# A change to a kernel

A Trainium2 kernel in raw Bass. Each change is traced through the code before it is run; then its result is given, and at the end why.

## The inputs

From the reference program:

~~~python
kernel_name = 'mk_decoder_preln_d4_seqx_r4_181b19'
~~~

The reference program's inputs, by name, type and shape:

~~~text
x: float32 [2, 512, 256]
ctx_1024: float32 [2, 1024, 256]
fside_BxSxS2_0: float32 [2, 512, 1024]
mask_BxS2_if1: int32 [2, 1024]
mask_BxSxS2_ik1: int32 [2, 512, 1024]
L0_attn_ln1_w: float32 [256]
L0_attn_ln1_b: float32 [256]
L0_attn_conv_w: float32 [256, 1, 4]
L0_attn_conv_b: float32 [256]
L0_attn_qk_w: float32 [256, 256]
L0_attn_v_w: float32 [256, 256]
L0_attn_g_w: float32 [256, 256]
L0_attn_g_b: float32 [256]
L0_attn_o_w: float32 [256, 256]
L0_attn_onorm_w: float32 [256]
L0_attn_onorm_b: float32 [256]
L0_attn_gamma_attn: float32 [16, 1, 1]
L0_attn_ln2_w: float32 [256]
L0_attn_ln2_b: float32 [256]
L0_attn_gate_w: float32 [1024, 256]
L0_attn_up_w: float32 [1024, 256]
L0_attn_down_w: float32 [256, 1024]
L0_attn_gamma1: float32 [256]
L0_attn_gamma2: float32 [256]
L0_ffn_A: float32 [6, 100, 16]
L0_ffn_B: float32 [6, 16, 256]
L0_ffn_w_gate: float32 [256, 6]
L0_ffn_wt_w: float32 [256, 256]
L0_ffn_wt_b: float32 [256]
L0_ffn_wd_w: float32 [256, 256]
L0_ffn_wd_b: float32 [256]
L0_ffn_scale: float32 [1]
L1_attn_time_mix_k: float32 [256]
L1_attn_time_mix_v: float32 [256]
L1_attn_time_mix_r: float32 [256]
L1_attn_W_k: float32 [256, 256]
L1_attn_W_v: float32 [256, 256]
L1_attn_W_r: float32 [256, 256]
L1_attn_W_o: float32 [256, 256]
L1_attn_time_decay: float32 [256]
L1_attn_time_first: float32 [256]
L1_xattn_W0: float32 [256, 256]
L1_xattn_W1: float32 [256, 256]
L1_ffn_w1: float32 [1024, 256]
L1_ffn_b1: float32 [1024]
L1_ffn_w2: float32 [256, 1024]
L1_ffn_b2: float32 [256]
L2_attn_w_qkv: float32 [3072, 256]
L2_attn_w_proj: float32 [256, 1024]
L2_attn_b_proj: float32 [256]
L2_xattn_wq_k: float32 [256, 256]
L2_xattn_wq_b: float32 [256]
L2_xattn_wk_k: float32 [256, 256]
L2_xattn_wk_b: float32 [256]
L2_xattn_wv_k: float32 [256, 256]
L2_xattn_wv_b: float32 [256]
L2_xattn_wo_k: float32 [256, 256]
L2_xattn_wo_b: float32 [256]
L2_ffn_Win: float32 [256, 64]
L2_ffn_bin_: float32 [64]
L2_ffn_W1: float32 [64, 16]
L2_ffn_b1: float32 [64, 16]
L2_ffn_W2: float32 [64, 16]
L2_ffn_b2: float32 [64]
L2_ffn_Wout: float32 [64, 256]
L2_ffn_bout: float32 [256]
L3_attn_W_attn: float32 [256, 768]
L3_attn_b_attn: float32 [768]
L3_attn_W_proj: float32 [256, 256]
L3_attn_b_proj: float32 [256]
L3_attn_temperature: float32 [1]
L3_xattn_Wq: float32 [1024, 256]
L3_xattn_bq: float32 [1024]
L3_xattn_Wk: float32 [1024, 256]
L3_xattn_bk: float32 [1024]
L3_xattn_Wv: float32 [1024, 256]
L3_xattn_bv: float32 [1024]
L3_xattn_Wo: float32 [256, 1024]
L3_xattn_bo: float32 [256]
L3_ffn_W1: float32 [1024, 256]
L3_ffn_b1: float32 [1024]
L3_ffn_W2: float32 [256, 1024]
L3_ffn_b2: float32 [256]
~~~

## The kernel

This version passes the check below. Parts that the changes do not touch are left out, as marked.

~~~python
from contextlib import ExitStack
import concourse.bass as bass
import concourse.mybir as mybir
import numpy as np
from concourse.alu_op_type import AluOpType as OP
ACT = mybir.ActivationFunctionType
AX = mybir.AxisListType
F32 = mybir.dt.float32
BF16 = mybir.dt.bfloat16
I32 = mybir.dt.int32
I16 = mybir.dt.int16
F32R = mybir.dt.float32r
B, S, D, S2 = 2, 512, 256, 1024
NT = B * S
P = 128
K = 1024
DC = D // P
FF = 1024
FC = FF // P
H = 16
# ... lines 21 to 49 left out
MHA = {
    "L2_attn": dict(groups=8, rows=64, dh=64),
    "L2_xattn": dict(dh=16),
    "L3_attn": dict(dh=16),
    "L3_xattn": dict(groups=8, rows=64, dh=64),
}
class Line:
    def __init__(self, sem, step):
        self.sem, self.step, self.n = sem, step, 0
class Signal:
    def __init__(self, line):
        self.line, self.base = line, line.n
    def __call__(self, n):
        return self.line.sem, self.base + n * self.line.step
    def up(self):
        self.line.n += self.line.step
        return self.line.sem, self.line.step
def view(t, off, *dims):
    n = int(np.prod(dims))
    ap = t[:, off:off + n]
    if len(dims) == 1:
        return ap
    names = "abcd"[:len(dims)]
    pat = "p (" + " ".join(names) + ") -> p " + " ".join(names)
    return ap.rearrange(pat, **{k: v for k, v in zip(names[1:], dims[1:])})
# ... lines 75 to 81 stand in the diff
        self.lines = {e: [Line(ctx.enter_context(nc.semaphore(f"{e}_{i}")), 16 if e == "dma" else 1)
                          for i in range(n)] for e, n in self.LINES.items()}
        self.turn = dict.fromkeys(self.LINES, 0)
        self.stage_end = Signal(Line(ctx.enter_context(nc.semaphore("stage_end")), 1))
        self.stages = 0
        self.ahead = {}
        self.address = {}
        def sb(name, cols, dt=F32):
            self.address[name] = -(-nc.sbuf_base // 32) * 32
            return ctx.enter_context(nc.sbuf_tensor(name, [P, cols], dt))
        self.X = view(sb("resid", DC * NT), 0, DC, NT)
        self.Hn = view(sb("normed", DC * NT), 0, DC, NT)
        self.ctxK = view(sb("ctx_keys", 16 * D), 0, 16, D)
        self.ctxT = view(sb("ctx_feat", DC * B * S2), 0, DC, B * S2)
        self.WA = sb("arena_a", 8192)
        self.WB = sb("arena_b", 8192)
        self.wst = [sb("head_weights", 3 * DC * P + P + 8), sb("head_weights_2", 3 * DC * P + P + 8)]
        self.extra = sb("extra", 2048)
        self.vec = sb("vecs", NVEC)
        self.one = sb("mean_matrix", P)
        self.iden = sb("identity", P)
        self.small = sb("small", 256)
        norm = sb("norm_parts", 3 * S)
        self.sq, self.tmp = view(norm, 0, DC, S), view(norm, 2 * S, S)
        const = sb("constants", 3)
        self.eps, self.ln15, self.e9 = (const[:, j:j + 1] for j in range(3))
        self.spare = sb("spare", 3840)
        self.ps = ctx.enter_context(nc.psum_tensor("ps", [P, 4096], F32))
    def signals(self, engine, n):
        lines = self.lines[engine]
        out = []
        for _ in range(n):
            out.append(Signal(lines[self.turn[engine] % len(lines)]))
            self.turn[engine] += 1
        return out
    def rounded(self, name, over, off, cols):
        return self.nc.alloc_sbuf_tensor_at(name, [P, cols], F32R, offset=self.address[over] + 4 * off)
    def slot(self, i):
        return self.ps[:, i * 1024:(i + 1) * 1024]
    def bank(self, i):
        return self.ps[:, i * S:(i + 1) * S]
    def beat(self, bank, n, of=None):
        ib = (of or self.iden)[:, :].bitcast(BF16)
        for _ in range(n):
# ... lines 126 to 131 stand in the diff
    def col(self, name, c=0):
        return self.vec[:, VCOL[name] + c:VCOL[name] + c + 1]
    def load_context(self, sp):
        sp.dma_start(self.ctxT, self.a["ctxT"].rearrange("(c p) t -> p c t", p=P)).then_inc(*self.ctx_in.up())
        sp.dma_start(self.ctxK, self.a["ctx_keys"].rearrange("(k p) d -> p k d", p=P)).then_inc(*self.ctx_in.up())
# ... lines 137 to 142 left out
        for e in (self.pe, self.dve, self.act, self.pool, self.sp):
            e.wait_ge(*self.stage_end(4 * self.stages))
class Norm:
    def __init__(self, k, src, dst, bank, sq, tmp, w=None, b=None, put=None, spare=None):
# ... lines 147 to 155 stand in the diff
            pe.wait_ge(*w)
        for c in range(DC):
            mm = pe.matmul(self.bank[n], self.k.one[:, :], self.src[n][:, c, :], start=c == 0, stop=c == 1)
        mm.then_inc(*self.mean_done.up())
    def centre(self, dve, n):
        dve.wait_ge(*self.mean_done(n + 1))
        for c in range(DC):
            op = dve.tensor_tensor(self.dst[n][:, c, :], self.src[n][:, c, :], self.bank[n], OP.subtract)
        op.then_inc(*self.centred.up())
    def square(self, act, n):
        act.wait_ge(*self.centred(n + 1))
        if n and self.shared:
            act.wait_ge(*self.var_done(n))
        act.activation(self.sq[n], self.dst[n], ACT.Square).then_inc(*self.squared.up())
    def var(self, pe, n, beats=0):
        self.k.beat(self.spare, beats)
# ... lines 172 to 174 left out
        mm.then_inc(*self.var_done.up())
    def root(self, act, n):
        act.wait_ge(*self.var_done(n + 1))
        if n and self.shared:
            act.wait_ge(*self.out(n))
        act.activation(self.tmp[n], self.bank[n], ACT.Ln, bias=self.k.eps).then_inc(*self.logged.up())
        act.wait_ge(*self.logged(n + 1))
        act.activation(self.tmp[n], self.tmp[n], ACT.Exp, scale=-0.5).then_inc(*self.rooted.up())
# ... lines 183 to 188 stand in the diff
                op = dve.tensor_tensor(final, dst[:, c, :], self.tmp[n], OP.mult)
                if c == 0:
                    op.then_inc(*self.scaled.up())
                continue
            dve.tensor_tensor(dst[:, c, :], dst[:, c, :], self.tmp[n], OP.mult).then_inc(*self.scaled.up())
# ... lines 194 to 199 stand in the diff
        if self.early < 1:
            self.mean(pe, 0)
        if self.early < 2:
            self.var(pe, 0, beats=9)
# ... lines 204 to 229 left out
def group(pe, ps, wT, src, kts, m, waits=()):
# ... lines 231 to 237 left out
def l0_attn(k):
    a, A, Bt, w = k.a, k.WA, k.WB, k.work
    W = {n: view(A, i * 512, 2, 256) for i, n in enumerate(("qk", "v", "g", "o"))}
# ... lines 241 to 246 left out
    tmp = [at(b, 7 * K, S) for b in range(B)]
# ... lines 248 to 261 left out
    Hn = k.halves(k.Hn)
    ln1, nxt = k.ln, k.next
    if nxt:
        nxt.early, nxt.second = 2, True
    bank = lambda *i: [k.bank(j) for j in i]
    ln1.sq, ln1.tmp, ln1.shared = sq, tmp, False
# ... lines 268 to 271 left out
    qk, sumsq, v_, g_, o_, gated, upped, downed = k.signals("pe", 8)
    k_out, k_sq, v_out, inverse, n_log, n_inv, g_out, o_out, silu, twice, widened = k.signals("act", 11)
    ratio, spread = k.signals("dve", 2)
    tap, decay, floored, khat, state, kr_done, decayed, memory, x2_done, hidden, resid = k.signals("dve", 11)
# ... lines 276 to 464 left out
    def widen(act, b):
        act.wait_ge(*spread(b + 1))
        for c in range(DC):
            act.activation(hpad[:, c, b, 3:], r3[b][:, c, :], ACT.Identity, scale=k.col("L0_attn_ln1_w", c),
                           bias=k.col("L0_attn_ln1_b", c)).then_inc(*widened.up())
    def keys(act, b):
        ps = k.ps[:, 4 * S:6 * S].rearrange("p (c s) -> p c s", c=DC)
# ... lines 472 to 702 left out
        raw, high, low = (view(t, 0, DC, FF)[:, :, j * 2 * P:(j + 1) * 2 * P] for t in (W_raw[which], W_high[which], W_low[which]))
# ... lines 704 to 711 left out
    ln, nxt = k.ln, k.next
    if nxt:
        nxt.early, nxt.second = 2, True
    scored, mixed = k.signals("pe", 2)
    (gelu,) = k.signals("act", 1)
    (resid,) = k.signals("dve", 1)
# ... lines 718 to 783 left out
    (loaded,) = k.signals("dma", 1)
    k.ahead["l0_ffn"] = loaded
    a, Bt, n = k.a, k.WB, E_ * L_
    for dst, src in ((view(Bt, 0, n)[0:R_, :], a["l0f_AT"]), (view(Bt, 600, E_, D)[0:R_], a["l0f_B"]),
                     (view(Bt, 2200, 2, n + E_)[:, :, n:n + E_], a["l0f_gate"]), (view(Bt, 3500, 2, D), a["l0f_wt"]),
                     (view(Bt, 4100, 2, D), a["l0f_wd"]), (view(Bt, 5000, E_), a["rank"]),
                     (view(Bt, 4700, D), a["l0f_wtb"].partition_broadcast(P))):
        sp.dma_start(dst, src).then_inc(*loaded.up())
def l0_ffn(k):
# ... lines 793 to 798 left out
    PT = view(w, 3 * K, E_, NT)
    prob = [view(w, 9 * K + 1024 * j, n) for j in range(2)]
# ... lines 801 to 807 left out
    ln, nxt = k.ln, k.next
    if nxt:
        nxt.early, nxt.second = 2, True
    l0_ffn_loads(k, k.sp)
    loaded = k.ahead["l0_ffn"]
    token, value, logit, turn, delta, down = k.signals("pe", 6)
    exped, turned, grown, logged = k.signals("act", 4)
    token_out, value_out, pick, weighed, z_done, bias_done, guard, resid = k.signals("dve", 8)
# ... lines 816 to 951 left out
        ps, s = k.slot(2 + it % 2), sm[it % 2]
# ... lines 953 to 1008 left out
    (loaded,) = k.signals("dma", 1)
# ... lines 1010 to 1014 left out
    rest, earlier, now = k.signals("pool", 3)
# ... lines 1016 to 1023 left out
        W, before = view(k.WA, 6144 + q * 512, 2, 256), view(k.extra, q * 512, 2, 256)
# ... lines 1025 to 1028 left out
        W = view(k.WA, 6144 + q * 512, 2, 256)
# ... lines 1030 to 1035 left out
    W = {n: view(A, 6144 + i * 512, 2, 256) for i, n in enumerate(("k", "v", "r", "o"))}
    before = {n: view(k.extra, i * 512, 2, 256) for i, n in enumerate("kvr")}
    at = lambda o: [view(w, (8 * b + o) * K, DC, S) for b in range(B)]
    mx, so, sc = at(0), at(1), at(2)
    kk, sp, sn, v, lr = at(3), at(4), at(5), at(6), at(7)
# ... lines 1041 to 1044 left out
    Hn = k.halves(k.Hn)
    ps = lambda i: k.ps[:, i * S:(i + 2) * S].rearrange("p (c s) -> p c s", c=DC)
    K_BANK, V_BANK, R_BANK = (0, 2), 6, 4
    ln, nxt = k.ln, k.next
    if nxt:
        nxt.early, nxt.second = 2, True
# ... lines 1051 to 1053 left out
    parts = ContextParts(k)
    k_, v_, r_, o_ = k.signals("pe", 4)
    k_out, uk_out, v_out, r_exp, r_log, prev_exp, new_exp, old_exp, cur_exp, total_log, inverse = k.signals("act", 11)
    setup, peak, lead, prev, new_diff, margin, old, cur_diff = k.signals("dve", 8)
    fresh, total, state, blend, cur_v, gate, y, resid = k.signals("dve", 8)
# ... lines 1059 to 1240 left out
    def __init__(self, k):
        self.k = k
        self.high, self.low = k.signals("dve", 1)[0], k.signals("pool", 1)[0]
        self.back = k.signals("dma", B)
        self.feat_high = [view(k.rounded("ctx_feat_high_0", "arena_b", 5120, DC * S2), 0, DC, S2)]
        self.feat_low = view(k.rounded("ctx_feat_low", "ctx_feat", 0, DC * B * S2), 0, DC, B * S2)
        k.ahead["ctx_parts"] = self
# ... lines 1248 to 1259 left out
        src, high, _ = part
        dve.tensor_scalar(high, src, 1.0, None, OP.mult).then_inc(*self.high.up())
    def split_low(self, pool, part, n):
        src, high, low = part
        pool.wait_ge(*self.high(n))
        pool.tensor_tensor(low, src, high.bitcast(F32), OP.subtract).then_inc(*self.low.up())
    def reload(self, sp, b):
        src = self.k.a["ctxT"].rearrange("(c p) t -> p c t", p=P)
# ... lines 1268 to 1270 left out
    def __init__(self, k, cols):
        self.am, self.s, self.inv, self.al = (cols[:, i:i + 1] for i in range(4))
        (self.over_all,) = k.signals("pool", 1)
        (self.done,) = k.signals("dve", 1)
    def largest(self, dve, src):
        dve.tensor_reduce(self.am, src, AX.X, OP.max, apply_absolute_value=True).then_inc(*self.done.up())
# ... lines 1277 to 1292 left out
    w_in, mask_in = k.ahead["l1_xattn"] = k.signals("dma", 2)
# ... lines 1294 to 1297 left out
    W = [view(Bt, 0, 2, D), view(Bt, 512, 2, D)]
    mraw, madd = view(Bt, 1024, B, S2).bitcast(I32), view(Bt, 1024 + 2 * K, B, S2)
    u = k.Hn
    parts = k.ahead["ctx_parts"]
# ... lines 1302 to 1306 left out
    prob = [view(w, (14 + j) * K, S2) for j in range(3)]
# ... lines 1308 to 1316 left out
    ln, nxt = k.ln, k.next
    if nxt:
        nxt.early, nxt.second = 2, True
    l1_xattn_loads(k, k.sp)
    w_in, mask_in = k.ahead["l1_xattn"]
    (ffn_in,) = k.signals("dma", 1)
    keyed, scored, turn, pv, finished = k.signals("pe", 5)
    key_out, exped, turned, put = k.signals("act", 4)
    masked, maxed, recip, added, resid, key_rest, turned_rest = k.signals("dve", 7)
# ... lines 1326 to 1337 left out
        for step in range(N + 3):
# ... lines 1339 to 1422 left out
        for step in range(N + 2):
# ... lines 1424 to 1464 left out
        for step in range(N + 3):
# ... lines 1466 to 1547 left out
    ln, nxt = k.ln, k.next
    if nxt:
        nxt.early, nxt.second = 1, True
    in_q, hid_q = Quantizer(k, view(k.small, 8, 4)), Quantizer(k, view(k.small, 12, 4))
    up, down, peak = k.signals("pe", 3)
    gelu, rounded_act = k.signals("act", 2)
    bias1, largest, whole, scaled1, bias2, scaled, rounded_dve, resid = k.signals("dve", 8)
    (x_early,) = k.signals("pool", 1)
    (fixed,) = k.signals("dve", 1)
    raw = k.ahead.get("values")
    ones, top, unround = view(w, 0, P)[0:1], view(k.small, 17, 1)[0:1], view(k.small, 16, 1)
# ... lines 1559 to 1562 left out
    rounded = lambda kt: rounded_act(kt - kt // 4) if on_act(kt) else rounded_dve(kt // 4 + 1)
# ... lines 1564 to 1709 left out
    def __init__(self, k):
        self.k, self.NEG, self.low_bias = k, view(k.WA, 0, B, 4, S2), k.small[:, 32:33]
        self.come = k.signals("dma", B)
        (self.biased,) = k.signals("dve", 1)
        (self.neg,) = k.signals("act", 1)
        k.ahead["masks"] = self
# ... lines 1716 to 1724 left out
        act.activation(flat, flat.bitcast(I32), ACT.Identity, scale=1e9, bias=self.low_bias).then_inc(*self.neg.up())
# ... lines 1726 to 1728 left out
    w_in = k.ahead["l2_attn"] = k.signals("dma", 2)
    for g in range(2):
        sp.dma_start(k.wst[g][:, 0:768], k.a["w_L2_attn"][g][:, 0:768]).then_inc(*w_in[g].up())
def l2_attn(k):
    a, w = k.a, k.work
    nh, rows, nk, G = 2, 64, S // P, MHA["L2_attn"]["groups"]
    q = [view(w, 2 * s * K, NT) for s in range(2)]
    kT = [view(w, (2 * s + 1) * K, NT) for s in range(2)]
    v = [view(w, (4 + s) * K, B, nk, P) for s in range(2)]
    NE, NS = 3, 2
# ... lines 1739 to 1745 left out
    PT = [view(k.WA, j * 4096, nh, nk, S) for j in range(2)]
# ... lines 1747 to 1749 left out
    weights = [x[:, 0:768] for x in k.wst]
    W = [[view(x, 256 * j, 2, P) for j in range(3)] for x in weights]
# ... lines 1752 to 1755 left out
    s_bank = [k.ps[:, 1024 * j:1024 * (j + 1)].rearrange("p (h s) -> p h s", h=2) for j in range(2)]
    t_bank = [k.bank(4 + j).bitcast(BF16) for j in range(2)]
    o_bank, p_bank = k.bank(6), k.bank(7)
    per = B * nk
    N = G * per
    unit = lambda i: (i // per, i % per // nk, i % nk)
    NAMES = [("q", 0), ("k", 0), ("q", 1), ("k", 1), ("v", 0), ("v", 1)]
    CHUNKS = [(0, what, n, at) for (what, n), at in zip(NAMES, (-3, -2, -1, 0, 1, 3))]
    for g in range(1, G):
        CHUNKS += [(g, what, n, per * (g - 1) + at) for (what, n), at in zip(NAMES, (2, 4, 5, 6, per, per + 1))]
    CHUNKS.sort(key=lambda ch: ch[3])
    chunk_at = {at: x for x, (_, _, _, at) in enumerate(CHUNKS)}
    made = lambda g, what: max(x for x, ch in enumerate(CHUNKS) if ch[0] == g and ch[1] in what) + 1
# ... lines 1769 to 1771 left out
    ln, nxt = k.ln, k.next
    if nxt:
        nxt.early, nxt.second = 2, True
    l2_attn_loads(k, k.sp)
    w_in = k.ahead["l2_attn"]
    (wo_in,) = k.signals("dma", 1)
    part, scored, turn, pv, final = k.signals("pe", 5)
    part_sign, signed, exped, turned_even, out_sign, fin, fin_sign = k.signals("act", 7)
    ready, part_int, truncated, inverse, whole, turned_odd, out_int, fin_step, resid = k.signals("dve", 9)
# ... lines 1781 to 1783 left out
    ln.sq[1], ln.tmp[1], ln.shared = view(w, 9 * K, DC, S), view(w, 10 * K, S), False
# ... lines 1785 to 1798 left out
        mm = pe.matmul(k.bank(FINAL[x]), wo[:, g, m * P:(m + 1) * P], oT[:, g, half(n)], start=g == 0, stop=g == G - 1)
# ... lines 1800 to 1811 left out
        for step in range(-3, N + 10):
# ... lines 1813 to 1903 left out
        for step in range(-2, N + 12):
# ... lines 1905 to 1967 left out
        for step in range(-2, N + 12):
# ... lines 1969 to 2027 left out
        for step in range(-7, N + 13):
# ... lines 2029 to 2067 left out
    def __init__(self, k):
        self.k, self.W = k, view(k.extra, 1024, 2, D)
        self.loaded, self.made, self.out = k.signals("dma", 1)[0], k.signals("pe", 1)[0], k.signals("act", 1)[0]
# ... lines 2071 to 2100 left out
def l2_xattn(k):
# ... lines 2102 to 2109 left out
    PT = [view(w, 4 * j * K, nk, S) for j in range(2)]
# ... lines 2111 to 2116 left out
    NP, NS = 4, 2
# ... lines 2118 to 2123 left out
    FIRST = [("q", 0, 0), ("k", 0, 0), ("k", 0, S), ("k", 0, 2 * S), ("k", 0, 3 * S), ("q", 0, S)]
    LATER = [("k", 1, t * S) for t in range(4)] + [("q", 1, t * S) for t in range(2)]
    CHUNKS = FIRST + LATER
    NF = len(FIRST)
# ... lines 2128 to 2166 left out
    def sync(sp):
# ... lines 2168 to 2186 left out
        for head in range(2, H):
            over = 8 * head - (4 if head % 2 == 0 else 8)
# ... lines 2189 to 2196 left out
    def chunk(pe, x, ps):
        which, m, t0 = CHUNKS[x]
        rows = k.Hn if which == "q" else k.ctxT
# ... lines 2200 to 2205 left out
    def tensor(pe):
# ... lines 2207 to 2218 left out
        for step in range(N + 11):
            i = step
            if i < N:
                h, b, qt = where(i)
                q0 = b * S + qt * P
# ... lines 2224 to 2367 left out
    def vector(dve):
# ... lines 2369 to 2377 left out
        def split_low(x):
            dve.wait_ge(*middle(x + 1))
            dve.tensor_tensor(parts[x][:, 2, :], rest[x][1], parts[x][:, 1, :], OP.subtract).then_inc(*low.up())
# ... lines 2381 to 2497 left out
def l2_ffn(k):
# ... lines 2499 to 2508 left out
    loaded = k.ahead["l2_ffn"]
# ... lines 2510 to 2560 left out
    def scalar(act):
# ... lines 2562 to 2564 left out
        def rise(n):
            for j in range(FC // 2):
                i = n * FC // 2 + j
                act.wait_ge(*up(i + 1))
                act.activation(hid[n][:, 2 * j, :], k.bank(ring[i % 2]), ACT.Relu,
                               bias=k.col("L2_ffn_b1", 2 * j)).then_inc(*relu_act.up())
# ... lines 2571 to 2610 left out
def l3_attn_loads(k, sp):
# ... lines 2612 to 2616 left out
    for dst, src in ((k.extra[:, 0:1536], a["w_L3_attn"][:, 0:1536]), (k.extra[:, 1536:1664], a["sums_L3"]),
# ... lines 2618 to 2620 left out
        sp.dma_start(dst, src).then_inc(*loaded.up())
def l3_attn(k):
# ... lines 2623 to 2626 left out
    W = {n: view(k.extra, 512 * j, 2, D) for j, n in enumerate("qkv")}
    sel = k.extra[:, 1536:1664]
    iden16, future = (k.extra[:, 1664 + o:1664 + e].bitcast(BF16) for o, e in ((0, 64), (64, 192)))
    bv, bqk = k.wst[0][:, 0:D], k.wst[0][:, D:D + 4]
    stack = {n: w[:, j * 8 * K:(j + 1) * 8 * K].bitcast(BF16).rearrange("p (b h t) -> p b h t", b=B, h=H) for j, n in enumerate("qk")}
    qs, ks = stack["q"], stack["k"]
    PT = [view(t, 0, QUADS, 1280) for t in (k.WA, k.WB)]
    O = [view(w, 16 * K + j * S, S) for j in range(4)] + [view(k.WA, 5120 + j * S, S) for j in range(4)]
    wo = view(k.WA, 7168, QUADS, D)
    causal, R = view(k.WB, 5120, S), view(k.WB, 6656, S)
    U = [view(k.WB, 5632 + j * S, S) for j in range(2)]
    dump = [view(k.WB, 7168 + j * S, S) for j in range(2)]
    top = [[view(k.extra, j * 256 + h * P, P)[0:16] for h in range(2)] for j in range(2)]
    pieces = [view(k.extra, 512 + j * P, P)[0:16].bitcast(BF16)[:, 0:256] for j in range(2)]
# ... lines 2641 to 2647 left out
    SEG = (0, S, 1024, 896)
    CHUNKS = [(n, m, t0) for m in range(DC) for t0 in (0, S) for n in "qk"]
    NC = len(CHUNKS)
    JOBS = CHUNKS[0:2] + [("v", 0, 0), ("v", 0, 1)] + CHUNKS[2:6] + [("v", 0, 2), ("v", 0, 3)] + CHUNKS[6:8]
    RING = (0, 1, 2, 4, 6, 7)
    rest = [[view(k.WB, (x % 3) * K + h * S, S) for h in range(2)] for x in range(NC)]
    parts = [view(k.WA, 768 * x, 768).bitcast(BF16).rearrange("p (j t) -> p j t", j=3) for x in range(NC)]
# ... lines 2655 to 2660 stand in the diff
    stored, fetched = k.signals("dma", 4), k.signals("dma", 8)
    part, valued, scored, turned, scored_t, pv, spread, final = k.signals("pe", 8)
    k_plain, hi, top_out, top_hi, exped, gathered, logged, inverse = k.signals("act", 8)
    q_plain, rest1, low, tempered, values, maxed, top_rest, top_low, resid, scaled = k.signals("dve", 10)
    middle, cleared, top_mid, put = k.signals("pool", 4)
    top_in = [even_in, odd_in]
    plain = lambda x: (q_plain if CHUNKS[x][0] == "q" else k_plain)(x // 2 + 1)
    unit = lambda u: (u // 8, u % 8 // 4, u % 4)
    def freed(y):
        what, _, j = JOBS[y]
        return values(j + 1) if what == "v" else plain(CHUNKS.index(JOBS[y]))
    def sync(sp):
        sp.dma_start(qs[0:BIAS], a["alibi_q"].bitcast(BF16)).then_inc(*const_in.up())
        sp.dma_start(ks[0:BIAS], a["alibi_k"].bitcast(BF16)).then_inc(*const_in.up())
        sp.dma_start(ks[ROWS:ROWS + 3], a["alibi_one"].bitcast(BF16)).then_inc(*const_in.up())
        for x, (which, m, t0) in enumerate(CHUNKS):
            if x == NC - 2:
                put_top(sp, 0)
            sp.wait_ge(*low(x + 1))
            row = 0
            for block in PIECES[which]:
                n, j = len(block), block[0]
                src = parts[x][:, 0:n, :] if which == "q" else parts[x][:, j:j + 1, :].broadcast_to([P, n, S])
                sp.dma_start(scr[which][m, t0 // S, row:row + n].rearrange("j p t -> p j t"), src).then_inc(
# ... lines 2685 to 2696 left out
    def put_top(sp, v):
# ... lines 2698 to 2700 left out
        for j in range(3):
            src = low_piece[v % 2] if j == 2 else pieces[v % 2][:, j * P:(j + 1) * P]
# ... lines 2703 to 2711 left out
    def tensor(pe):
        ln.open_tensor(pe)
        pe.wait_ge(*loaded(7))
        for y, (what, m, j) in enumerate(JOBS):
# ... lines 2716 to 2718 left out
            for kt in range(2 if what == "v" else 1):
                for c in range(DC):
                    if what == "v":
                        t0 = (2 * j + kt) * P
# ... lines 2723 to 2736 left out
        for s in range(SLOTS + LAG + 1):
            u = s - LAG
            if s < SLOTS:
# ... lines 2740 to 2743 left out
                for qt in range(4):
                    i, n, q0 = 4 * s + qt, (qt + 1) * P, qt * P
# ... lines 2746 to 2788 left out
    def transposed(pe, u, late):
# ... lines 2790 to 2797 left out
        for kt in ((2, 3) if late else (0, 1)):
            q0, n = kt * P, S - kt * P
            dst = slim[:, SEG[kt] - 896:SEG[kt] - 896 + n] if late else wide[:, SEG[kt]:SEG[kt] + n]
# ... lines 2801 to 2827 left out
    def scalar(act):
# ... lines 2829 to 2840 left out
        for s in range(SLOTS + LAG + 1):
            u = s - LAG
            if 0 <= u < SLOTS:
# ... lines 2844 to 2847 left out
                for late in range(2):
# ... lines 2849 to 2851 left out
                    dst = PT[v % 2][:, j, 896:1280] if late else PT[v % 2][:, j, 0:896]
# ... lines 2853 to 2882 left out
    def vector(dve):
# ... lines 2884 to 2918 left out
        for s in range(SLOTS):
            for qt in range(4):
# ... lines 2921 to 2927 left out
                dve.tensor_tensor_reduce(dump[i % 2][:, 0:n], A_BANK[i % 3][:, 0:n], causal[:, S - n:S], -1.0, BIG * 3e8,
                                         OP.add, OP.min, mm_[:, i % 64:i % 64 + 1]).then_inc(*maxed.up())
# ... lines 2930 to 2938 left out
        dve.wait_ge(*inverse(8))
        dve.tensor_tensor(O[7], U[1], R, OP.mult).then_inc(*scaled.up())
        absorb(dve, 1)
    def finish(dve, x):
        dve.wait_ge(*middle(x + 1))
        dve.tensor_tensor(parts[x][:, 2, :], rest[x][1], parts[x][:, 1, :], OP.subtract).then_inc(*low.up())
    def difference(dve, p):
        dve.wait_ge(*top_hi(p + 1))
        dve.tensor_tensor(top[p % 2][1], top[p % 2][0], pieces[p % 2][:, 0:P], OP.subtract).then_inc(*top_rest.up())
    def last_piece(dve, p):
        dve.wait_ge(*top_mid(p + 1))
        dve.tensor_tensor(low_piece[p % 2], top[p % 2][1], pieces[p % 2][:, P:2 * P], OP.subtract).then_inc(*top_low.up())
# ... lines 2951 to 2956 left out
    def gpsimd(pool):
        pool.memset(vh[:, :, :, dh:], 0.0).then_inc(*cleared.up())
        pool.wait_ge(*cleared(1))
        pool.memset(vh[:, :, :, dh:dh + 1], 1.0).then_inc(*cleared.up())
# ... lines 2961 to 2966 stand in the diff
                p = s // 4 - 1
                pool.wait_ge(*top_rest(p + 1))
                if p >= 2:
                    pool.wait_ge(*top_in[p % 2](3 * (p // 2)))
# ... lines 2971 to 2976 stand in the diff
    sync(k.sp)
    tensor(k.pe)
# ... lines 2979 to 2984 stand in the diff
    w_in = k.ahead["l3_xattn"] = k.signals("dma", 2)
    for g in range(2):
        sp.dma_start(k.wst[g][:, 0:898], k.a["w_L3_xattn"][g]).then_inc(*w_in[g].up())
# ... lines 2988 to 2995 stand in the diff
    W = [[view(x, 256 * j, 2, P) for j in range(3)] for x in weights]
    causal, wo, oT = view(k.WB, 0, S), view(k.WB, S, G, D), view(k.WA, 0, G, NT)
    NP = 4
    spare = k.ctxK.rearrange("p k d -> p (k d)")
    prob = [spare[:, j * K:(j + 1) * K].rearrange("p (h s) -> p h s", h=nh) for j in range(NP)]
# ... lines 3001 to 3003 left out
    s_bank = [k.ps[:, 1024 * j:1024 * (j + 1)].rearrange("p (h s) -> p h s", h=2) for j in range(2)]
    t_bank, o_bank, p_bank = [k.bank(4), k.bank(5)], k.bank(6), k.bank(7)
    per = B * nk
    N = G * per
    unit = lambda i: (i // per, i % per // nk, i % nk)
    n_keys = lambda i: (i % nk + 1) * P
    CHUNKS = [(0, what, n, at) for what, n, at in (("k", 0, -6), ("q", 0, -5), ("k", 1, -4), ("v", 0, -3), ("q", 1, 0),
                                                   ("v", 1, 1))]
    for g in range(G):
        if g:
            CHUNKS += [(g, "v", n, per * g + n) for n in range(B)]
        if g + 1 < G:
# ... lines 3016 to 3042 stand in the diff
        for step in range(-6, N + 7):
# ... lines 3044 to 3059 stand in the diff
                pe.wait_ge(*weighed(2 * i + 2))
                for h in range(nh):
                    if i:
                        pe.wait_ge(*(turned_0, turned_1)[h](i))
                    for kt in range(i % nk + 1):
                        mm = pe.transpose(t_bank[h][:, kt * P:(kt + 1) * P], prob[i % NP][:, h, kt * P:(kt + 1) * P],
                                          k.iden[:, :])
                    mm.then_inc(*turn.up())
            if step in chunk_at:
                x = chunk_at[step]
                g, what, n, _ = CHUNKS[x]
                pe.wait_ge(*w_in[g % 2](g // 2 + 1))
                ps = chunk_bank(x)
                if x >= 4:
                    pe.wait_ge(*chunk_out(x - 1))
                if 2 <= x <= 4:
                    pe.wait_ge(*chunk_out(x - 2))
                if step == 2 * per:
                    pe.wait_ge(*ternary(9))
                if what == "v":
                    for j in range(4):
                        for c in range(DC):
                            k0 = n * S2 + j * P
# ... lines 3083 to 3094 stand in the diff
            if step == 2 * per - 1:
                pe.wait_ge(*ternary(8))
                pe.wait_ge(*chunk_out(x))
                pe.matmul(p_bank[:, 0:8], k.one[:, :], am, start=True, stop=True).then_inc(*magnitude.up())
            i = step - 7
            if 0 <= i < N:
                j, kt = i // nk, i % nk
                g, b = j // B, j % B
                if kt == 0:
                    pe.wait_ge(*v_out(2 * g + 2))
                    pe.wait_ge(*turned_0(nk * j + nk))
                    pe.wait_ge(*turned_1(nk * j + nk))
                    if j:
                        pe.wait_ge(*gathered(j))
                for h in range(nh):
                    mm = pe.matmul(o_bank[h * rows:(h + 1) * rows, kt * P:S], v[g % 2][:, b, kt, h * rows:(h + 1) * rows],
# ... lines 3111 to 3117 left out
    def close(pe, n):
        pe.wait_ge(*gathered(N // nk - 1 + n))
        for m in range(DC):
            for g in range(G):
                mm = pe.matmul(k.bank(2 * n + m), wo[:, g, m * P:(m + 1) * P], oT[:, g, half(n)], start=g == 0,
                               stop=g == G - 1)
            mm.then_inc(*final.up())
            if n and nxt:
                if m == 0:
                    pe.wait_ge(*turned_0(N))
# ... lines 3128 to 3131 left out
    def scalar(act):
        ln.open_scalar(act)
        for step in range(-6, N + 8):
            i = step - 8
            if 0 <= i < N and i % nk == nk - 1:
                j = i // nk
                act.wait_ge(*pv(j + 1))
                act.activation(oT[:, j // B, half(j % B)], o_bank, ACT.Copy).then_inc(*gathered.up())
            i = step - 1
            if 0 <= i < N:
                n = n_keys(i)
                for h in range(nh):
                    act.wait_ge(*maxed(2 * i + h + 1))
                    if i >= 4:
                        act.wait_ge(*inverse(i - 3))
                    act.activation(prob[i % NP][:, h, 0:n], prob[i % NP][:, h, 0:n], ACT.Exp, scale=-1.0,
                                   bias=minmax[i % 4][:, h:h + 1],
                                   accum_out=sums[i % 4][:, h:h + 1]).then_inc(*exped.up())
# ... lines 3150 to 3161 stand in the diff
            if 0 <= i < N:
                qt, j, nt = i % nk, i // nk, i % nk + 1
                act.wait_ge(*turn(2 * i + 1))
                if j >= 2:
                    act.wait_ge(*pv(j - 1))
                act.activation(PT[j % 2][:, 0, 0:nt, qt * P:(qt + 1) * P],
                               t_bank[0][:, 0:nt * P].rearrange("p (k t) -> p k t", t=P),
                               ACT.Copy).then_inc(*turned_0.up())
# ... lines 3170 to 3172 left out
    def vector(dve):
        ln.open_vector(dve)
        for step in range(-6, N + 4):
            i = step - 1
            if 0 <= i < N:
                n = n_keys(i)
                dve.wait_ge(*scored(i + 1))
                if i == 0:
                    dve.wait_ge(*consts_in(2))
                if i >= NP:
# ... lines 3183 to 3189 stand in the diff
            if 0 <= i < N:
                dve.wait_ge(*exped(2 * i + 2))
                if i >= 4:
                    dve.wait_ge(*weighed(2 * i - 6))
                dve.reciprocal(recip[i % 4], sums[i % 4]).then_inc(*inverse.up())
            if step - 1 in chunk_at:
# ... lines 3196 to 3207 stand in the diff
                        dve.wait_ge(*pv(B * (g - 1)))
                    dve.tensor_tensor(v[s][:, n], chunk_bank(x).rearrange("p (k d) -> p k d", k=4),
                                      weights[s][:, 768:896].unsqueeze(1).broadcast_to([P, 4, P]),
                                      OP.add).then_inc(*v_out.up())
# ... lines 3212 to 3214 left out
            if 0 <= i < N:
# ... lines 3216 to 3219 left out
                dve.tensor_copy(PT[j % 2][:, 1, 0:nt, qt * P:(qt + 1) * P],
                                t_bank[1][:, 0:nt * P].rearrange("p (k t) -> p k t", t=P)).then_inc(*turned_1.up())
# ... lines 3222 to 3225 left out
    def round_weights(dve, step):
        if step == 3:
            dve.wait_ge(*ffn_in(1))
        if 3 <= step < 11:
            p = step - 3
            dve.tensor_reduce(am[:, p:p + 1], k.WB[:, 2560 + S * p:2560 + S * p + S], AX.X, OP.add,
                              apply_absolute_value=True).then_inc(*ternary.up())
        if step == 2 * per:
            dve.wait_ge(*magnitude(1))
            dve.tensor_reduce(scale, p_bank[:, 0:8].rearrange("p (j c) -> p j c", j=2), AX.X, OP.add).then_inc(*ternary.up())
            dve.wait_ge(*ternary(9))
            dve.tensor_scalar(scale, scale, D / (P * 2048), 1e-8, OP.mult, OP.max).then_inc(*ternary.up())
            dve.wait_ge(*ternary(10))
            dve.reciprocal(inv, scale).then_inc(*ternary.up())
# ... lines 3240 to 3246 stand in the diff
            elif op == 1:
                dve.tensor_scalar(part, part, ROUND, 1.0, OP.subtract, OP.min).then_inc(*ternary.up())
            else:
                dve.tensor_scalar(tern[:, piece(p)], part, -1.0, None, OP.max).then_inc(*ternary.up())
    def accept(dve, n):
        for m in range(DC):
            dve.wait_ge(*final(2 * n + m + 1))
            op = dve.scalar_tensor_tensor(out=k.X[:, m, half(n)], in0=k.bank(2 * n + m), scalar=k.col("L3_xattn_bo", m),
                                          in1=k.X[:, m, half(n)], op0=OP.add, op1=OP.add)
        op.then_inc(*resid.up())
    def gpsimd(pool):
        for step in range(N + 2):
            i = step - 2
            if i >= 0:
                n = n_keys(i)
                pool.wait_ge(*inverse(i + 1))
# ... lines 3263 to 3268 stand in the diff
    vector(k.dve)
    gpsimd(k.pool)
def l3_ffn(k):
    W1 = k.tern[:, 0:2048].rearrange("p (c f) -> p c f", c=2)
    W2 = k.tern[:, 2048:4096].rearrange("p (c f) -> p c f", c=FC)
    parts = k.scope.enter_context(k.nc.sbuf_tensor("parts", [P, 10 * S + 4 * NT], F32R))
    xhi, xlo = ([view(parts, o + n * NT, DC, S) for n in range(B)] for o in (0, 2 * NT))
    hid = [view(k.WA, j * S, S) for j in range(4)]
    hhi = [view(parts, 4 * NT + j * S, S) for j in range(4)]
    hlo = [view(parts, 4 * NT + (4 + j) * S, S) for j in range(4)]
    Hn = k.halves(k.Hn)
    UP, DOWN = (0, 1), ((2, 3), (6, 7))
    ln = k.ln
    (stored,) = k.signals("dma", 1)
    up, down = k.signals("pe", 2)
    x_high, gelu = k.signals("act", 2)
    x_low, high, low, resid = k.signals("dve", 4)
# ... lines 3286 to 3370 left out
def decoder(nc, a, stages):
    with ExitStack() as ctx:
# ... lines 3373 to 3375 left out
        rows = a["xT"].rearrange("(c p) t -> p c t", p=P)
# ... lines 3377 to 3395 left out
        for i, s in enumerate(order):
# ... lines 3397 to 3399 left out
            with ExitStack() as scope:
                stage, cols = STAGES[s][:2]
                if stage is l3_xattn:
                    k.tern = ctx.enter_context(nc.sbuf_tensor("ternary_weights", [P, 4096], F32R))
                k.scope = scope
                if cols:
                    k.address["work"] = -(-nc.sbuf_base // 32) * 32
                    k.work = scope.enter_context(nc.sbuf_tensor(f"work_{s}", [P, cols], F32))
# ... lines 3408 to 3422 left out
def lay_out(i):
# ... lines 3424 to 3484 left out
    for n, (ws, bs, wo) in heads.items():
        if MHA[n]["dh"] == 16:
            ws, bs = list(ws), list(bs)
# ... lines 3488 to 3494 left out
        G, rows, dh = MHA[n]["groups"], MHA[n]["rows"], MHA[n]["dh"]
# ... lines 3496 to 3511 left out
    rest, pos = np.array([start * start ** h for h in range(H)], f), np.tile(np.arange(S, dtype=f), B)
    q_rows, k_rows = np.zeros((12, H, NT), np.uint16), np.zeros((12, H, NT), np.uint16)
    for j in range(3):
        piece = bf16(rest)
        rest = rest - widen(piece)
# ... lines 3517 to 3543 left out
~~~

## The check

Each version is built for the chip and then run in the instruction-level simulator with its race detector on. The run must end, and the outputs must be finite and agree with the reference within bounds. A version can fail by a data race, a semaphore race, a deadlock, NaN or inf, wrong values, a read of memory that it has not written, or a refusal by the build. The simulator fills memory that was never written with NaN and refuses most reads of bytes that still belong to an earlier tile.

## Change 1, to the kernel above

~~~diff
--- before.py
+++ after.py
@@ -75,7 +75,7 @@
 def half(n):
     return slice(n * S, (n + 1) * S)
 class Kernel:
-    LINES = dict(pe=24, dve=36, act=30, pool=16, dma=26)
+    LINES = dict(pe=26, dve=42, act=34, pool=18, dma=28)
     def __init__(self, nc, ctx, aps):
         self.nc, self.a = nc, aps
         self.pe, self.dve, self.act, self.pool, self.sp = nc.tensor, nc.vector, nc.scalar, nc.gpsimd, nc.sync
@@ -126,6 +126,8 @@
             self.pe.matmul(bank, ib[:, 0:P], ib.unsqueeze(1).broadcast_to([P, 2, 2 * P]), start=True, stop=True)
     def halves(self, t):
         return [t[:, :, half(n)] for n in range(B)]
+    def pieces(self, t):
+        return [[t[:, c * NT + n * S:c * NT + (n + 1) * S] for c in range(DC)] for n in range(B)]
     def entry(self, banks, spare):
         return Norm(self, self.halves(self.X), self.halves(self.Hn), [self.bank(i) for i in banks], [self.sq] * 2,
                     [self.tmp] * 2, spare=self.bank(spare))
@@ -147,9 +149,13 @@
         self.k, self.src, self.dst, self.bank, self.sq, self.tmp = k, src, dst, bank, sq, tmp
         self.w, self.b, self.put, self.spare = w, b, put, spare
         self.shared, self.early, self.second = sq[0] is sq[1], 0, False
+        self.high = self.low = None
         self.mean_done, self.var_done = k.signals("pe", 2)
         self.squared, self.logged, self.rooted = k.signals("act", 3)
         self.centred, self.scaled, self.out = k.signals("dve", 3)
+    def parts(self, high, low):
+        self.high, self.low = high, low
+        self.topped, self.rest = self.k.signals("dve", 2)
     def mean(self, pe, n, *ready, beats=0):
         self.k.beat(self.spare, beats)
         for w in ready:
@@ -183,6 +189,9 @@
     def scale(self, dve, n):
         k, dst = self.k, self.dst[n]
         dve.wait_ge(*self.rooted(n + 1))
+        if self.high:
+            for c in range(DC):
+                dve.tensor_tensor(self.high[n][c], dst[:, c, :], self.tmp[n], OP.mult).then_inc(*self.topped.up())
         for c in range(DC):
             final = dst[:, c, :] if self.put is None else self.put[n][:, c, :]
             if self.w is None:
@@ -194,6 +203,12 @@
             dve.wait_ge(*self.scaled(2 * n + c + 1))
             op = dve.tensor_scalar(final, dst[:, c, :], k.col(self.w, c), k.col(self.b, c), OP.mult, OP.add)
         op.then_inc(*self.out.up())
+        if self.high:
+            dve.wait_ge(*self.topped(2 * n + 2))
+            dve.wait_ge(*self.out(n + 1))
+            for c in range(DC):
+                dve.tensor_tensor(self.low[n][c], dst[:, c, :], self.high[n][c].bitcast(F32),
+                                  OP.subtract).then_inc(*self.rest.up())
     def rows(self, n, c):
         return self.out(n + 1) if c else self.scaled(n + 1)
     def begin_tensor(self, pe):
@@ -2655,6 +2670,9 @@
     ln, nxt = k.ln, k.next
     if nxt:
         nxt.early, nxt.second = 2, True
+    causal_parts = CausalParts(k) if nxt else None
+    if nxt:
+        nxt.parts(causal_parts.x_high, causal_parts.x_low)
     l3_attn_loads(k, k.sp)
     loaded = k.ahead[name]
     const_in, even_in, odd_in = k.signals("dma", 3)
@@ -2961,6 +2979,8 @@
         for x in range(NC):
             pool.wait_ge(*rest1(x + 1))
             pool.tensor_scalar(parts[x][:, 1, :], rest[x][1], 1.0, 0.0, OP.mult, OP.add).then_inc(*middle.up())
+        if nxt:
+            causal_parts.split_context(pool)
         for s in range(SLOTS + LAG + 1):
             u = s - LAG
             if s % 4 == 0 and 4 <= s <= SLOTS:
@@ -2971,6 +2991,9 @@
                 pool.tensor_scalar(pieces[p % 2][:, P:2 * P], top[p % 2][1], 1.0, 0.0, OP.mult, OP.add).then_inc(*top_mid.up())
             if u >= 5 and u % 4 == 1:
                 normalise(pool, (u - 2) // 4)
+        if nxt:
+            for g in range(2):
+                causal_parts.split_weights(pool, g, k.ahead["l3_xattn"][g](1))
     def normalise(pool, v):
         pool.wait_ge(*inverse(v + 1))
         pool.tensor_tensor(O[v], U[v % 2], R, OP.mult).then_inc(*put.up())
@@ -2979,6 +3002,43 @@
     scalar(k.act)
     vector(k.dve)
     gpsimd(k.pool)
+class CausalParts:
+    def __init__(self, k):
+        self.k = k
+        self.x_high = [[k.rounded(f"causal_x_high_{n}{c}", over, o, S)[:, :] for c, (over, o) in enumerate(places)]
+                       for n, places in enumerate(((("extra", 512), ("extra", 1024)), (("extra", 1536), ("arena_b", 7680))))]
+        self.x_low = k.pieces(k.rounded("causal_x_low", "normed", 0, DC * NT))
+        self.raw = [[k.ctxT[:, c, n * S2:n * S2 + S] for c in range(DC)] for n in range(B)]
+        high = k.rounded("causal_ctx_high", "spare", 0, 2048)
+        low = k.rounded("causal_ctx_low", "spare", 2048, 1536)
+        self.ctx_high = [[view(high, (2 * n + c) * S, S) for c in range(DC)] for n in range(B)]
+        self.ctx_low = [[view(low, c * S, S) for c in range(DC)],
+                        [view(low, 2 * S, S), k.rounded("causal_ctx_low_b", "arena_b", 6656, S)[:, :]]]
+        q_high = [k.rounded("causal_wq_high_0", "spare", 3584, 2 * P), k.rounded("causal_wq_high_1", "norm_parts", 0, 2 * P)]
+        k_high = [k.rounded(f"causal_wk_high_{g}", "arena_b", 7168 + 2 * P * g, 2 * P) for g in range(2)]
+        w_low = [k.rounded(f"causal_w_low_{g}", n, 0, 4 * P) for g, n in enumerate(("head_weights", "head_weights_2"))]
+        self.w_high = [[view(t[g], 0, 2, P) for t in (q_high, k_high)] for g in range(2)]
+        self.w_low = [[view(w_low[g], 256 * j, 2, P) for j in range(2)] for g in range(2)]
+        self.w_raw = [[view(k.wst[g], 256 * j, 2, P) for j in range(2)] for g in range(2)]
+        self.ctx_top, self.ctx_rest, self.w_top, self.w_rest = k.signals("pool", 4)
+        k.ahead["causal_parts"] = self
+    def split_context(self, pool):
+        for n in range(B):
+            for c in range(DC):
+                pool.tensor_scalar(self.ctx_high[n][c], self.raw[n][c], 1.0, 0.0, OP.mult, OP.add).then_inc(*self.ctx_top.up())
+        for n in range(B):
+            for c in range(DC):
+                pool.wait_ge(*self.ctx_top(2 * n + c + 1))
+                pool.tensor_tensor(self.ctx_low[n][c], self.raw[n][c], self.ctx_high[n][c].bitcast(F32),
+                                   OP.subtract).then_inc(*self.ctx_rest.up())
+    def split_weights(self, pool, g, loaded):
+        pool.wait_ge(*loaded)
+        for j in range(2):
+            pool.tensor_scalar(self.w_high[g % 2][j], self.w_raw[g % 2][j], 1.0, 0.0, OP.mult, OP.add).then_inc(*self.w_top.up())
+        for j in range(2):
+            pool.wait_ge(*self.w_top(2 * g + j + 1))
+            pool.tensor_tensor(self.w_low[g % 2][j], self.w_raw[g % 2][j], self.w_high[g % 2][j].bitcast(F32),
+                               OP.subtract).then_inc(*self.w_rest.up())
 def l3_xattn_loads(k, sp):
     if "l3_xattn" in k.ahead:
         return
@@ -2988,8 +3048,12 @@
 def l3_xattn(k):
     a, w = k.a, k.work
     nh, rows, nk, G = 2, 64, S // P, MHA["L3_xattn"]["groups"]
-    q = [view(w, s * K, NT) for s in range(2)]
-    kT = [view(w, (2 + s) * K, NT) for s in range(2)]
+    parts = k.ahead["causal_parts"]
+    blocks = k.rounded("causal_qk", "work", 0, 4 * K)
+    q_high, k_high, q_low = ([view(blocks, (3 * o + j) * S, S) for j in range(min(3, 8 - 3 * o))] for o in range(3))
+    unused = [k.rounded(f"causal_qk_{c}{n}", "ctx_feat", c * NT * 2 + n * S2 + S, S)[:, :] for c in range(DC) for n in range(B)]
+    q_low, k_low = [*q_low, unused[0]], unused[1:]
+    qk_high, qk_low = dict(q=q_high, k=k_high), dict(q=q_low, k=k_low)
     v = [view(w, (4 + s) * K, B, nk, P) for s in range(2)]
     PT = [view(w, (6 + 4 * j) * K, nh, nk, S) for j in range(2)]
     weights = [x[:, 0:898] for x in k.wst]
@@ -3016,27 +3080,30 @@
             CHUNKS += [(g + 1, what, n, per * g + at) for what, n, at in
                        (("q", 0, 2), ("k", 0, 3), ("q", 1, 4), ("k", 1, 5))]
     chunk_at = {at: x for x, (_, _, _, at) in enumerate(CHUNKS)}
+    QK = [x for x, ch in enumerate(CHUNKS) if ch[1] != "v"]
+    place = {CHUNKS[x][:3]: y + 1 for y, x in enumerate(QK)}
+    made = lambda g, n: max(place[g, "q", n], place[g, "k", n])
     ln, nxt = k.ln, k.next
     if nxt:
         nxt.early, nxt.second = 2, True
     l3_xattn_loads(k, k.sp)
     w_in = k.ahead["l3_xattn"]
-    tern, tmp, piece = k.tern, k.extra[:, 0:2048], lambda p: slice(S * p, S * p + S)
+    tern, tmp, piece = k.tern, k.extra[:, 0:S], lambda p: slice(S * p, S * p + S)
     am, scale, inv = (view(k.small, o, n) for o, n in ((200, 8), (208, 2), (210, 2)))
     consts_in, ffn_in = k.signals("dma", 2)
     part, scored, turn, pv, final, magnitude = k.signals("pe", 6)
-    k_out, exped, turned_0, gathered = k.signals("act", 4)
-    q_out, v_out, maxed, inverse, turned_1, resid, ternary = k.signals("dve", 7)
+    top, exped, turned_0, gathered = k.signals("act", 4)
+    rest, v_out, maxed, inverse, turned_1, resid, ternary = k.signals("dve", 7)
     (weighed,) = k.signals("pool", 1)
     chunk_bank = lambda x: t_bank[0] if x in (1, 3) else p_bank
-    chunk_out = lambda x: {"q": q_out, "k": k_out, "v": v_out}[CHUNKS[x][1]](2 * CHUNKS[x][0] + CHUNKS[x][2] + 1)
+    chunk_out = lambda x: (v_out(2 * CHUNKS[x][0] + CHUNKS[x][2] + 1) if CHUNKS[x][1] == "v" else rest(place[CHUNKS[x][:3]]))
     def sync(sp):
         sp.dma_start(causal, a["causal"]).then_inc(*consts_in.up())
         sp.dma_start(wo, a["wo_L3_xattn"]).then_inc(*consts_in.up())
         sp.dma_start(k.WB[:, 2560:6656], a["w_l3_ffn"]).then_inc(*ffn_in.up())
         for g in range(2, G):
             sp.wait_ge(*v_out(2 * g - 2))
-            sp.wait_ge(*k_out(2 * g - 2))
+            sp.wait_ge(*rest(max(place[g - 2, what, n] for what in "qk" for n in range(B))))
             sp.dma_start(weights[g % 2], a["w_L3_xattn"][g]).then_inc(*w_in[g % 2].up())
     def tensor(pe):
         ln.open_tensor(pe)
@@ -3044,16 +3111,17 @@
             i = step
             if 0 <= i < N:
                 g, b, qt = unit(i)
-                n, q0 = n_keys(i), b * S + qt * P
+                n = n_keys(i)
+                j = (2 * g + b) % 3
                 if i % nk == 0:
-                    pe.wait_ge(*q_out(2 * g + b + 1))
-                    pe.wait_ge(*k_out(2 * g + b + 1))
+                    pe.wait_ge(*rest(made(g, b)))
                 if i >= 2:
                     pe.wait_ge(*maxed(2 * i - 2))
-                for h in range(nh):
-                    r = slice(h * rows, (h + 1) * rows)
-                    mm = pe.matmul(s_bank[i % 2][:, h, 0:n], q[g % 2][r, q0:q0 + P], kT[g % 2][r, b * S:b * S + n],
-                                   start=True, stop=True)
+                for qs, ks in ((q_high, k_high), (q_high, k_low), (q_low, k_high)):
+                    for h in range(nh):
+                        r = slice(h * rows, (h + 1) * rows)
+                        mm = pe.matmul(s_bank[i % 2][:, h, 0:n], qs[j][r, qt * P:(qt + 1) * P], ks[j][r, 0:n],
+                                       start=ks is k_high and qs is q_high, stop=qs is q_low)
                 mm.then_inc(*scored.up())
             i = step - 3
             if 0 <= i < N:
@@ -3083,12 +3151,18 @@
                             mm = pe.matmul(ps[:, j * P:(j + 1) * P], k.ctxT[:, c, k0:k0 + P], W[g % 2][2][:, c, :],
                                            start=c == 0, stop=c == 1)
                 else:
-                    src, t0 = (k.Hn, n * S) if what == "q" else (k.ctxT, n * S2)
+                    high, low = (parts.x_high, parts.x_low) if what == "q" else (parts.ctx_high, parts.ctx_low)
+                    w_high, w_low = (ws[g % 2][what == "k"] for ws in (parts.w_high, parts.w_low))
+                    pe.wait_ge(*parts.w_rest(2 * g + 2))
                     for c in range(DC):
-                        if g == 0 and what == "q":
-                            pe.wait_ge(*ln.rows(n, c))
-                        mm = pe.matmul(ps, W[g % 2][what == "k"][:, c, :], src[:, c, t0:t0 + S], start=c == 0,
-                                       stop=c == 1)
+                        if g == 0:
+                            pe.wait_ge(*(ln.topped if what == "q" else parts.ctx_top)(2 * n + c + 1))
+                        pe.matmul(ps, w_high[:, c, :], high[n][c], start=c == 0, stop=False)
+                        pe.matmul(ps, w_low[:, c, :], high[n][c], start=False, stop=False)
+                    for c in range(DC):
+                        if g == 0:
+                            pe.wait_ge(*(ln.rest if what == "q" else parts.ctx_rest)(2 * n + c + 1))
+                        mm = pe.matmul(ps, w_high[:, c, :], low[n][c], start=False, stop=c == 1)
                 mm.then_inc(*part.up())
             if step == -5:
                 ln.var(pe, 1)
@@ -3150,12 +3224,13 @@
             if step - 1 in chunk_at:
                 x = chunk_at[step - 1]
                 g, what, n, _ = CHUNKS[x]
-                if what == "k":
+                if what != "v":
+                    y = 2 * g + n
                     act.wait_ge(*part(x + 1))
-                    if g >= 2:
-                        act.wait_ge(*scored(per * (g - 1)))
-                    act.activation(kT[g % 2][:, half(n)], chunk_bank(x), ACT.Identity,
-                                   bias=weights[g % 2][:, 897:898]).then_inc(*k_out.up())
+                    if y >= 3:
+                        act.wait_ge(*scored(nk * (y - 2)))
+                    act.activation(qk_high[what][y % 3], chunk_bank(x), ACT.Identity,
+                                   bias=weights[g % 2][:, 896 + (what == "k"):897 + (what == "k")]).then_inc(*top.up())
             if step == -4:
                 ln.root(act, 1)
             i = step - 3
@@ -3183,7 +3258,7 @@
                     dve.wait_ge(*turn(2 * (i - NP) + 2))
                     dve.wait_ge(*exped(2 * (i - NP) + 2))
                 for h in range(nh):
-                    dve.tensor_tensor_reduce(prob[i % NP][:, h, 0:n], s_bank[i % 2][:, h, 0:n], causal[:, S - n:S], -1.0,
+                    dve.tensor_tensor_reduce(prob[i % NP][:, h, 0:n], s_bank[i % 2][:, h, 0:n], causal[:, S - n:S], -0.125,
                                              BIG * 3e8, OP.add, OP.min, minmax[i % 4][:, h:h + 1]).then_inc(*maxed.up())
             round_weights(dve, step)
             i = step - 2
@@ -3196,12 +3271,12 @@
                 x = chunk_at[step - 1]
                 g, what, n, _ = CHUNKS[x]
                 s = g % 2
-                if what == "q":
-                    dve.wait_ge(*part(x + 1))
-                    if g >= 2:
-                        dve.wait_ge(*scored(per * (g - 1)))
-                    dve.tensor_scalar(q[s][:, half(n)], chunk_bank(x), weights[s][:, 896:897], 0.125, OP.add,
-                                      OP.mult).then_inc(*q_out.up())
+                if what != "v":
+                    y = (2 * g + n) % 3
+                    dve.wait_ge(*top(place[g, what, n]))
+                    dve.scalar_tensor_tensor(out=qk_low[what][y], in0=chunk_bank(x),
+                                             scalar=weights[s][:, 896 + (what == "k"):897 + (what == "k")],
+                                             in1=qk_high[what][y].bitcast(F32), op0=OP.add, op1=OP.subtract).then_inc(*rest.up())
                 if what == "v":
                     dve.wait_ge(*part(x + 1))
                     if g >= 2:
@@ -3240,7 +3315,7 @@
         x = step - 2 * per - 1
         if 0 <= x < 24:
             p, op = divmod(x, 3)
-            part, src = tmp[:, piece(p % 4)], k.WB[:, 2560 + S * p:2560 + S * p + S]
+            part, src = tmp, k.WB[:, 2560 + S * p:2560 + S * p + S]
             dve.wait_ge(*ternary(11 + x))
             if op == 0:
                 dve.tensor_scalar(part, src, inv[:, p // 4:p // 4 + 1], ROUND, OP.mult, OP.add).then_inc(*ternary.up())
@@ -3263,6 +3338,9 @@
                 for h in range(nh):
                     pool.tensor_scalar(prob[i % NP][:, h, 0:n], prob[i % NP][:, h, 0:n], recip[i % 4][:, h:h + 1], 1.0,
                                        OP.mult, OP.mult).then_inc(*weighed.up())
+            if step % per == per - 1 and step // per + 2 < G:
+                g = step // per + 2
+                parts.split_weights(pool, g, w_in[g % 2](g // 2 + 1))
     sync(k.sp)
     tensor(k.pe)
     scalar(k.act)
~~~

### Trace

1. The diff, hunk by hunk.
   - `LINES` raises the semaphore counts per engine by 2 to 6.
   - `pieces` adds a per-half, per-chunk view.
   - `Norm` gains `parts`, plus `topped` and `rest` on DVE; `scale` writes `high` and then `low`.
   - `l3_attn` builds `CausalParts(k)`. Its pool stream gains `split_context` before the slot loop and `split_weights` for g = 0, 1 after it.
   - `CausalParts` places F32R aliases in extra, arena_b, normed, spare, norm_parts and both head_weights.
   - `l3_xattn`: q/k become three rotating high/low blocks, some in unused ctx_feat columns.
   - Chunk matmuls become three products, and scores become three products. ACT writes the high part and DVE the low part.
   - The 0.125 moves into the reduce, `tmp` shrinks to 512 columns, and pool splits later weights.

2. Block indices in `l3_xattn`. `blocks` has 4096 columns, or eight blocks of 512. o=0 gives q_high 0,1,2; o=1 gives k_high 3,4,5; o=2 gives `min(3, 2)`=2 blocks, 6 and 7. `unused` starts at c*2048 + n*1024 + 512, so 512, 1536, 2560 and 3584. One goes to q_low and three to k_low, which makes three of each. Keys read `k0 = n * S2 + j * P` with j<4, so columns 0..511 of each half. `v` starts at 4K, past the blocks. No overlap.

3. Reuse of blocks. y = 2g+n. At y=3, block 0 is rewritten after `scored(nk * (y - 2))` = scored(4), which covers units 0..3 of y=0. At y=15 the wait is scored(52), units 48..51 being y=12. DVE's low write waits on `top`, which follows that wait. PE reads after `rest(made(g, b))`, counted in CHUNKS order through `place`. Closed.

4. Accumulation in the score bank. The order is (high, high) start for h=0,1, then (high, low), then (low, high) stop. The two heads lie in h*512 columns, hence different 2 KiB banks, so one start does not clear the other's bits (the Trainium skill's PSUM page limits clearing to the output's bank). Closed.

5. Chunk matmuls: start at c=0 on w_high·high, then w_low·high, then w_high·low with stop at c=1. `w_rest(2 * g + 2)` matches two increments per g. `topped(2 * n + c + 1)` and `ctx_rest(2 * n + c + 1)` match two increments per n. Bank release uses `rest`, emitted by DVE after ACT's `top`, so both readers are done. Closed.

6. The scale. Causal was combined with -1.0 times s; now -0.125 times unscaled q·k, and Exp keeps scale -1.0. The old q carried (q+b)*0.125, so this is equal. `tmp` with one piece: each op waits `ternary(11 + x)`, so p's third op has finished before p+1 writes. Closed.

7. `x_high`: extra 512, 1024 and 1536, and arena_b 7680. In `l3_attn` these are `pieces`, sel/iden16/future and dump[1]. DVE writes them in the next norm's `scale`, which follows rooted, hence the final products. The earlier readers appear finished by then; the deciding waits are left out.

8. `ctx_low[1][1]` is `k.rounded("causal_ctx_low_b", "arena_b", 6656, S)`. In `l3_attn`, `R = view(k.WB, 6656, S)`, and `self.WB = sb("arena_b", 8192)`. These are the same bytes. `split_context` writes them before the slot loop. `normalise` then reads R after `inverse(v + 1)`, and DVE reads it after `inverse(8)`, so R is filled later in the same loop. PE would then use reciprocals as the low part of context half 1, chunk 1. The early pool write is probably ordered before R through top_mid, so this does not point to a race.

9. `q_high[1]` is `rounded("causal_wq_high_1", "norm_parts", 0, 2 * P)`: columns 0..255. `self.sq` is `view(norm, 0, DC, S)`, columns 0..1023 of the same tensor. `entry` gives `[self.sq] * 2`, so both halves square into these columns. Is the write held until the next norm has finished with sq?

10. The pool stream in `l3_attn`: the last `normalise` needs `u % 4 == 1`, then `split_weights(pool, g, k.ahead["l3_xattn"][g](1))`. It waits only on the weight DMA. It never waits on `squared` or `var_done`.

11. On the other side, the next norm has `early, second = 2, True`, so mean 0 and var 0 run in `l3_attn`'s tail, and `ln.var(pe, 1)` is issued at step -5 of `l3_xattn`. `square` has ACT write sq[n] after `centred(n + 1)` and, for n=1, `var_done(1)`. Neither `centred(1)` nor `var_done(1)` depends on the pool's `w_top`. PE then reads sq in `var`. The pool write of columns 0..255 and half 0's square and var in `l3_attn`'s tail share no semaphore. If the split runs first, square overwrites the weights; if it runs between, the variance reads weights. A reassignment of that norm's sq in left-out lines could lift this; none is printed for this stage.

12. Later weight splits: at step%16 = 15, g = step//16+2, waiting for the DMA of g, which waits on `rest` and `v_out` of g-2. PE's last use of those weights precedes `rest`. Closed.

13. Weighing. Step 8 shows the low part of one context block replaced by R on every schedule. Step 11 shows pool and ACT writing norm_parts columns 0..255 with nothing ordering them, which the race detector reports earlier, during the run. The forecast is a data race, with wrong values as the second candidate.

Verdict before the run: it fails with a data race (chance of passing: 8 in 100).

### Result

The version failed with a data race.

~~~text
RaceCondition: Single-core race (core 0)
WRITE(norm_parts) without proper synchronization with prior op READ(causal_wq_high_1_12459) which is Pool instruction #455, but this WRITE is only synchronized with Pool instructions through #448.
Prior Instruction I-14317 :  PL TensorTensor wait:S[pool_8]>=5 out=[dt.float32r@causal_w_low_1_12463_set:[[512, 128], [1, 256]]] in=[dt.float32@head_weights_2_set:[[904, 128], [1, 256]], dt.float32@causal_wq_high_1_12459_set:[[256, 128], [1, 256]]] op=AluOpType.subtract  update:S[pool_9]++1
Current Instruction I-13742 : ACT Activation wait:S[dve_38]>=10 out=[dt.float32@norm_parts_set:[[1536, 128], [1, 1024]]] in=[dt.float32@normed_set:[[2048, 128], [1024, 2], [1, 512]], 0, 1, 0] func=ActivationFunctionType.Square  update:S[act_21]++1
~~~

## Trying a fix

Steps 9 to 11 found the race. The message's prior, Pool #455, is the second weight group's subtract, reading `causal_wq_high_1` after `pool_8` >= 5. ACT's Square, waiting on `dve_38` >= 10, writes 1024 columns of `norm_parts` and covers Pool only through #448. That group must wait for `ln.var_done(2)`. Step 8's overwrite by R is mended too, after `scaled(1)`.

~~~diff
--- before.py
+++ after.py
@@ -2993,6 +2993,7 @@
                 normalise(pool, (u - 2) // 4)
         if nxt:
-            for g in range(2):
-                causal_parts.split_weights(pool, g, k.ahead["l3_xattn"][g](1))
+            pool.wait_ge(*scaled(1))
+            causal_parts.split_context_low(pool, DC * B - 1)
+            causal_parts.split_weights(pool, 0, k.ahead["l3_xattn"][0](1))
     def normalise(pool, v):
         pool.wait_ge(*inverse(v + 1))
@@ -3027,9 +3028,11 @@
             for c in range(DC):
                 pool.tensor_scalar(self.ctx_high[n][c], self.raw[n][c], 1.0, 0.0, OP.mult, OP.add).then_inc(*self.ctx_top.up())
-        for n in range(B):
-            for c in range(DC):
-                pool.wait_ge(*self.ctx_top(2 * n + c + 1))
-                pool.tensor_tensor(self.ctx_low[n][c], self.raw[n][c], self.ctx_high[n][c].bitcast(F32),
-                                   OP.subtract).then_inc(*self.ctx_rest.up())
+        for i in range(DC * B - 1):
+            self.split_context_low(pool, i)
+    def split_context_low(self, pool, i):
+        n, c = divmod(i, DC)
+        pool.wait_ge(*self.ctx_top(i + 1))
+        pool.tensor_tensor(self.ctx_low[n][c], self.raw[n][c], self.ctx_high[n][c].bitcast(F32),
+                           OP.subtract).then_inc(*self.ctx_rest.up())
     def split_weights(self, pool, g, loaded):
         pool.wait_ge(*loaded)
@@ -3331,4 +3334,6 @@
         op.then_inc(*resid.up())
     def gpsimd(pool):
+        pool.wait_ge(*ln.var_done(2))
+        parts.split_weights(pool, 1, w_in[1](1))
         for step in range(N + 2):
             i = step - 2
~~~

Both halves' squares have been read when `var_done(2)` arrives. PE issues that product at step -5 and first needs the second weight group at step 2, so no cycle forms. The last context low part follows the final read of R, and the counts keep their order. The risk is a second race in left-out lines, over `extra`, `spare` or a head weight buffer, or an error bound missed; the patch itself adds no space. Chance of passing: 74 in 100.

The patched version passed the check.

The run confirms that with both waits the check ends clean; the patched version was not run on a chip. The patch cures the reported race and, as far as the printed lines show, step 8's overwrite. It gives up the second weight group's split in `l3_attn`'s tail, and it puts the first group's split behind `scaled(1)`, a wait meant for the bytes of R. The R hunk was never run alone, so the run does not prove it was needed.

## Why change 1 failed

The deciding rule is from the Trainium skill's architecture page: engines run in parallel and only semaphores order them, so a chip can be harmed too. Square landing after the split destroys g=1's query weights before PE reads them, and a split between square and var spoils the variance. Before the change these columns held, in the printed code, only the norm's own data, and `centred`, `squared` and `var_done` ordered its engines.

For step 8's fault the rule is that a semaphore orders accesses but does not keep a value: a shared range may be filled only after the last read of the value that its earlier owner left there, and the earlier owner may not write it again before the new value's last read.

The trace in hindsight. Step 9 found the shared bytes and step 11 decided it. Its pair was Pool's write; the detector named Pool's read of the same columns, the same fault. The message settles step 11's doubt, whether left-out lines reassign that norm's sq: this Square does write `norm_parts`.

False steps: step 12, "step%16 = 15, g = step//16+2": `per = B * nk` is 8, so step%8 = 7 and g = step//8+2. Step 2, "Keys read `k0 = n * S2 + j * P`": that line is in the `"v"` branch; keys use `ctx_high` and `ctx_low`. Step 7's list omits `W["k"]` and `W["v"]`, at extra 512 and 1024. Step 10's "It waits only on the weight DMA" omits `w_top`, Pool's own signal, which orders neither ACT nor PE before the split.

Step 7 and step 8's fill of R rest on left-out lines. No run showed step 8's fault; the patched version removes it by splitting that part after `scaled(1)`.

To carry over. When a change places a new tensor over a norm's scratch columns, list that norm's own writes and reads and find the semaphore by which the new writer waits for the last of them, including a next norm started early. Where the norm comes after the new owner instead, its first write must be ordered after the new owner's last read and write.
